# A change to a kernel

A Trainium2 kernel in raw Bass for eight cores. Each change is traced through the code before it is run; then its result is given, and at the end why.

## The inputs

From the reference program:

~~~python
kernel_name = 'mk_prb_d1_jaxref_1024_a08d0b'
def setup_inputs(seed: int = 0):
    np.random.seed(seed)
    _w = jnp.asarray
    def _L0_attn_setup():
        import jax, jax.numpy as jnp
        import numpy as np
        NUM_HEADS = 16
        PAD_ID = 0.0
        key = jax.random.key(seed)
        ks = jax.random.split(key, 9)
        B, T, C = (2, 2048, 1024)
        x = jax.random.normal(ks[0], (B, T, C), dtype=jnp.float32)
        lim = (6.0 / (C + C)) ** 0.5
        def w(k):
            return jax.random.uniform(k, (C, C), dtype=jnp.float32, minval=-lim, maxval=lim)
        def b(k):
            return jax.random.uniform(k, (C,), dtype=jnp.float32)
        return {'x': x, 'wq_w': w(ks[1]), 'wq_b': b(ks[2]), 'wk_w': w(ks[3]), 'wk_b': b(ks[4]), 'wv_w': w(ks[5]), 'wv_b': b(ks[6]), 'wo_w': w(ks[7]), 'wo_b': b(ks[8])}
    _L0_attn_in = _L0_attn_setup()
    def _L0_ffn_setup():
        import jax, jax.numpy as jnp
        import numpy as np
        B, S, D_MODEL, D_HIDDEN = (4, 2048, 1024, 4096)
        def act_quant(x):
            scale = 127.0 / jnp.clip(jnp.max(jnp.abs(x), axis=-1, keepdims=True), 1e-05)
            return jnp.clip(jnp.round(x * scale), -128, 127) / scale
        def weight_quant(w):
            scale = 1.0 / jnp.clip(jnp.mean(jnp.abs(w)), 1e-05)
            return jnp.clip(jnp.round(w * scale), -1, 1) / scale
        def bit_linear(x, w):
            xq = x + jax.lax.stop_gradient(act_quant(x) - x)
            wq = w + jax.lax.stop_gradient(weight_quant(w) - w)
            return jnp.einsum('bsd,hd->bsh', xq, wq)
        def depthwise_conv1d(x_bcl, w, b):
            y = jax.lax.conv_general_dilated(x_bcl, w, window_strides=(1,), padding=[(1, 1)], dimension_numbers=('NCH', 'OIH', 'NCH'), feature_group_count=x_bcl.shape[1])
            return y + b[None, :, None]
        key = jax.random.key(seed)
        ks = jax.random.split(key, 5)
        lim1 = 1.0 / np.sqrt(D_MODEL)
        lim2 = 1.0 / np.sqrt(D_HIDDEN)
        limc = 1.0 / np.sqrt(3.0)
        return {'x': jax.random.normal(ks[0], (B, S, D_MODEL), dtype=jnp.float32), 'w1': jax.random.uniform(ks[1], (D_HIDDEN, D_MODEL), jnp.float32, -lim1, lim1), 'conv_w': jax.random.uniform(ks[2], (D_HIDDEN, 1, 3), jnp.float32, -limc, limc), 'conv_b': jax.random.uniform(ks[3], (D_HIDDEN,), jnp.float32, -limc, limc), 'w2': jax.random.uniform(ks[4], (D_MODEL, D_HIDDEN), jnp.float32, -lim2, lim2)}
    _L0_ffn_in = _L0_ffn_setup()
    _d = {
        "L0_attn_x": _L0_attn_in["x"],
        "L0_attn_wq_w": _L0_attn_in["wq_w"],
        "L0_attn_wq_b": _L0_attn_in["wq_b"],
        "L0_attn_wk_w": _L0_attn_in["wk_w"],
        "L0_attn_wk_b": _L0_attn_in["wk_b"],
        "L0_attn_wv_w": _L0_attn_in["wv_w"],
        "L0_attn_wv_b": _L0_attn_in["wv_b"],
        "L0_attn_wo_w": _L0_attn_in["wo_w"],
        "L0_attn_wo_b": _L0_attn_in["wo_b"],
        "L0_ffn_w1": _L0_ffn_in["w1"],
        "L0_ffn_conv_w": _L0_ffn_in["conv_w"],
        "L0_ffn_conv_b": _L0_ffn_in["conv_b"],
        "L0_ffn_w2": _L0_ffn_in["w2"],
    }
    _x0 = _d["L0_attn_x"]
    _d["L0_attn_x"] = jax.random.normal(jax.random.fold_in(jax.random.key(seed), 1), (8, 2048, 1024), dtype=_x0.dtype)
    del _x0
    return _d
~~~

## The kernel

This version passes the check below. Parts that the changes do not touch are left out, as marked.

~~~python
import numpy as np
import ml_dtypes
from contextlib import ExitStack
import concourse.bass as bass
import concourse.mybir as mybir
from concourse.bass_utils import run_bass_kernel_spmd
from concourse.alu_op_type import AluOpType as OP
F32 = mybir.dt.float32
BF16 = mybir.dt.bfloat16
FP8 = mybir.dt.float8e4
AF = mybir.ActivationFunctionType
AX = mybir.AxisListType.X
T, C, H, DH, DF = 2048, 1024, 16, 64, 4096
NT = T // 128
NCH = C // 128
NJC = DF // 128
NHP = H // 2
QB = 512
NQB = T // QB
TBS = 512
NTB = T // TBS
M32 = 12582912.0
M64 = 6755399441055744.0
EPS = 1e-5
B0 = 20.0
W1CH = 32
W2CH = 32
NP = 5
NB1 = 4
def _build():
    nc = bass.Bass("TRN2", target_bir_lowering=False)
    def din(name, shape, dt=F32):
        return nc.dram_tensor(name, list(shape), dt, kind="ExternalInput").ap()
    x_d = din("x", (T, C))
    wq_d = din("wq_t", (8, 128, 1024)); wk_d = din("wk_t", (8, 128, 1024))
    wv_d = din("wv_t", (4, 128, 2048)); wo_d = din("wo_t", (C, C))
    w1_d = din("w1_t", (C, DF)); w2_d = din("w2_t", (DF, C))
    cw_d = din("cw", (128, 96)); cb_d = din("cb", (128, 32))
    bq_d = din("bq", (128, 8)); bk_d = din("bk", (128, 8))
    bv_d = din("bv", (128, 8)); bob_d = din("bob", (128, C))
# ... lines 41 to 43 left out
    out_d = nc.dram_tensor("out", [T, C], F32, kind="ExternalOutput").ap()
    w1q_d = nc.dram_tensor("w1q_stage", [NJC // 2, 128, 2048], FP8, kind="Internal").ap()
    w2q_d = nc.dram_tensor("w2q_stage", [NJC // 2, 128, 2048], FP8, kind="Internal").ap()
    res_d = nc.dram_tensor("res_stage", [T, C], F32, kind="Internal").ap()
    st = ExitStack()
    E = st.enter_context
    semn, cnt = {}, {}
    def sem(name):
        if name not in semn:
            semn[name] = E(nc.semaphore(name))
            cnt[name] = 0
        return semn[name]
    def inc(name, by=1):
        sem(name); cnt[name] += by
        return cnt[name]
    def val(name):
        sem(name); return cnt[name]
    identf = E(nc.sbuf_tensor("identf_s", [128, 128], F32))
    identb = E(nc.sbuf_tensor("identb_s", [128, 128], BF16))
    ones128 = E(nc.sbuf_tensor("ones128_s", [128, 128], F32))
    bqc = E(nc.sbuf_tensor("bqc", [128, 8], F32))
    bkc = E(nc.sbuf_tensor("bkc", [128, 8], F32))
    bvc = E(nc.sbuf_tensor("bvc", [128, 8], F32))
    cws = E(nc.sbuf_tensor("cws", [128, 96], F32))
    cwe = E(nc.sbuf_tensor("cwe_s", [128, 192], F32))
    cbc = E(nc.sbuf_tensor("cbc", [128, 32], F32))
    meff = E(nc.sbuf_tensor("meff", [128, 1], F32))
    meffneg = E(nc.sbuf_tensor("meffneg", [128, 1], F32))
    keep = E(nc.sbuf_tensor("keep", [128, 16], F32))
    negm = E(nc.sbuf_tensor("negm", [128, 16], F32))
    rstd = E(nc.sbuf_tensor("rstd", [128, 16], F32))
    mvar = E(nc.sbuf_tensor("mvar", [128, 2 * 16], F32))
    mvv = mvar.ap().rearrange("p (t k) -> p t k", k=2)
    vpe = E(nc.sbuf_tensor("vpe", [128, 16], F32))
    mhalf = E(nc.sbuf_tensor("mhalf", [128, 1], F32))
    shc = E(nc.sbuf_tensor("shc", [128, 16], F32))
    bst = E(nc.sbuf_tensor("bst", [128, 2 * 12], F32))
    wsum = E(nc.sbuf_tensor("wsum", [128, 2 * 32], F32))
    sw = E(nc.sbuf_tensor("sw", [128, 2], F32))
    mw = E(nc.sbuf_tensor("mw", [128, 2], F32))
    tiny = E(nc.sbuf_tensor("tiny", [128, 16], F32))
    mx4 = E(nc.sbuf_tensor("mx4", [128, 4], F32))
    rc4 = E(nc.sbuf_tensor("rc4", [128, 4], F32))
    rden = E(nc.sbuf_tensor("rden", [128, 8], F32))
    xqT = E(nc.sbuf_tensor("xqT", [128, NCH * 2048], BF16))
    xqTv = xqT.ap().rearrange("p (c t) -> p c t", c=NCH)
    att = ExitStack()
    A = att.enter_context
    xnT = A(nc.sbuf_tensor("xnT", [128, NCH * 2048], BF16))
    xnTv = xnT.ap().rearrange("p (c t) -> p c t", c=NCH)
    wv_sb = A(nc.sbuf_tensor("wv_sb", [128, 2 * 4096], BF16))
    wqk = A(nc.sbuf_tensor("wqk", [128, 4 * 1024], BF16))
    g_xh = nc.sbuf_tensor("xhead", [128, 8 * 1024], F32); xh = g_xh.__enter__()
    g_xh.__exit__(None, None, None)
    ctx = A(nc.sbuf_tensor("ctx", [128, NCH * 2048], BF16))
    ctxv = ctx.ap().rearrange("p (c t) -> p c t", c=NCH)
    strm = A(nc.sbuf_tensor("strm", [128, 4 * 1024], F32))
    g_z8 = nc.sbuf_tensor("z8", [128, 4 * 1024], FP8); z8 = g_z8.__enter__()
    g_z8.__exit__(None, None, None)
    qbuf = A(nc.sbuf_tensor("qbuf", [128, 2 * 1024], BF16))
    kT = A(nc.sbuf_tensor("kroll", [128, 2 * 2048], BF16))
    kTv = kT.ap().rearrange("p (s t) -> p s t", s=2)
    qT = A(nc.sbuf_tensor("qT", [128, 4 * 512], BF16))
    v_sb = A(nc.sbuf_tensor("v_sb", [128, NT * H * 65], BF16))
    v_v = v_sb.ap().rearrange("p (t h d) -> p t h d", t=NT, h=H)
    probs = A(nc.sbuf_tensor("probs", [128, NP * 1024], BF16))
    cn = A(nc.sbuf_tensor("cn", [128, 2 * 512], BF16))
    cnv = cn.ap().rearrange("p (s q d) -> p s q d", s=2, q=4)
    psV = A(nc.psum_tensor("psV", [128, 1024], F32))
    psQ = A(nc.psum_tensor("psQ", [128, 1024], F32))
    psS = A(nc.psum_tensor("psS", [128, 2048], F32))
    blk = E(nc.Block())
    def on(engname, fn):
        getattr(blk, engname)(fn)
    def w_src(ch):
        if ch < W1CH:
            r, h = ch // 4, ch % 4
            return w1_d[r * 128:(r + 1) * 128, h * 1024:(h + 1) * 1024]
        return w2_d[(ch - W1CH) * 128:(ch - W1CH + 1) * 128, :]
    NW = W1CH + W2CH
    NIT = NHP * NQB
    NSTEP = NIT * NT
    HS = NT - 6
    jobs = []
    head_after = {4: [("k", 0, 0)], 8: [("k", 0, 1)], 12: [("k", 0, 2)], 16: [("k", 0, 3)],
                  5: [("q", 0, 0)], 14: [("q", 1, 0)]}
    V_AT = (5, 6, 6, 7, 7, 8, 9, 9, 10, 10, 11, 12, 13, 14, 15, 16)
    for ti in range(NT):
        head_after.setdefault(V_AT[ti], []).append(("v", ti, 0))
    head_after = {i: head_after.get(i, []) for i in range(NT + 1)}
    for i in range(1, NT + 1):
        jobs += head_after[i]
    strm_items = []
    for n in range(NT):
        strm_items += [("w", ch) for ch in range(4 * n, 4 * n + 4)] + [("x", n)]
    strm_items.insert(strm_items.index(("x", NT - 1)), ("m", 0))
    strm_items += [("gap", 0)] + [("z", ch) for ch in range(NW)]
    part_us = {"w": [1.2], "x": [0.9, 1.2, 0.5, 1.8], "m": [0.3], "gap": [14.0],
               "z": [0.8, 0.8, 0.9]}
    evac_us = {"k": 0.75, "q": 0.75, "v": 0.5, "m": 1.0}
    norm_us = 1.3
    n_pieces = {"k": 8, "q": 8, "v": 8, "m": 1}
    last_piece = {k: n - 1 for k, n in n_pieces.items()}
    piece_cost = {"k": 1.0, "q": 1.0, "v": 0.55, "m": 0.5}
    evac_steps = {"k": 2, "q": 2, "v": 2, "m": 2}
    cap_full = [1.2, 2.4, 2.4, 0.6, 0.6] + [1.8] * 11
    cap_less = [1.0, 2.0, 2.0, 0.4, 0.4] + [1.2] * 11
    due = {}
    for it in range(NIT):
        hp, s0 = it // NQB, it * NT
        big = [("v", (2 * it + m) % NT, 1 + (2 * it + m) // NT) for m in range(2)
               if 2 * it + m < 3 * NT]
        if hp < NHP - 1:
            big.insert(0, ("k", hp + 1, it % NQB))
        if it < NIT - 2:
            big.insert(1 if it >= 4 else 0, ("q", it + 2, 0))
        for m, job in enumerate(big):
            due[job] = max(HS + 1, s0 + (0, 4, 8, 10)[m])
    def place_jobs():
        pieces = {i: [] for i in range(NSTEP)}
        wait_list = sorted(due, key=lambda jb: due[jb])
        free_at, last = [HS + 2, HS + 2], 1
        cur, nxt, credit = None, 0, 0
        for step in range(HS, NSTEP):
            cap = cap_full if step < 25 * NT else cap_less
            credit = min(credit + cap[step % NT], 2.3)
            while credit > 0.3:
                ready = [jb for jb in wait_list if due[jb] <= step]
                small = [jb for jb in ready if jb[0] == "m"]
                big = [jb for jb in ready if jb[0] in "kqv"]
                free = [b for b in (1 - last, last) if free_at[b] <= step]
                if cur is not None and small and n_pieces[cur[0]] - nxt >= 3 and (
                        free_at[1 - bank[cur]] <= step):
                    job, p, b = small[0], 0, 1 - bank[cur]
                elif cur is not None:
                    job, p, b = cur, nxt, bank[cur]
                elif free and ready:
                    job, p, b = (big or small)[0], 0, free[0]
                else:
                    break
                if p == 0:
                    wait_list.remove(job)
                    bank[job] = last = b
                pieces[step].append((job, p))
                credit -= piece_cost[job[0]]
                if p == n_pieces[job[0]] - 1:
                    free_at[b] = step + evac_steps[job[0]]
                    cur = None if job == cur else cur
                else:
                    cur, nxt = job, p + 1
        assert cur is None and not wait_list, (cur, wait_list)
        return pieces
    bank = {j: n % 2 for n, j in enumerate(jobs)}
    step_pieces = place_jobs()
    room = []
    for i in range(NSTEP):
        used = sum(evac_us[j[0]] for j, p in step_pieces[i] if p == last_piece[j[0]])
        used += norm_us if i % NT == 1 and i >= NT else 0
        room.append(1.1 - used)
    room_at, acc = [], 0.0
    for i in range(NSTEP):
        acc = max(0.0, acc + room[i]) if HS + 2 <= i < NSTEP - 40 else acc
        room_at.append(max(acc, room_at[-1] if i else 0.0))
    total_us = sum(sum(part_us[k]) for k, _ in strm_items)
    step_strm = {i: [] for i in range(NSTEP)}
    ready_m = 0
    acc = 0.0
    for kind, n in strm_items:
        for part, us in enumerate(part_us[kind]):
            pos = acc / total_us * room_at[-1]
            i = next(i for i in range(NSTEP) if room_at[i] > pos)
            if kind != "gap":
                step_strm[i].append((kind, n, part))
            if kind == "m":
                ready_m = i
            acc += us
    due[("m", 0, 0)] = ready_m + 4
    step_pieces = place_jobs()
    first_z = min(i for i in range(NSTEP) for e in step_strm[i] if e[0] == "z")
    done_at = {jb: step for step in range(NSTEP) for jb, p in step_pieces[step]}
    assert done_at[("m", 0, 0)] < first_z
    assert all(done_at[("q", it, 0)] < it * NT - 2 for it in range(2, NIT))
    assert all(done_at[("k", hp, b)] < hp * 64 + 4 * b - 2 for hp in range(1, NHP) for b in range(4))
    assert all(done_at[("v", ti, q)] < q * 128 + ti - 1 for q in range(1, 4) for ti in range(NT))
    step_jobs = {i: [j for j, p in step_pieces[i] if p == last_piece[j[0]]] for i in range(NSTEP)}
    for i in range(NSTEP):
        jobs += step_jobs[i]
    bank[("t", NIT - 1, 0)] = 1 - bank[jobs[-1]]
    jobs.append(("t", NIT - 1, 0))
    jidx = {j: n for n, j in enumerate(jobs)}
    prev_in_bank = {j: max((n for n, e in enumerate(jobs[:jidx[j]]) if bank[e] == bank[j]),
                           default=None) for j in jobs}
    NJOB = len(jobs)
    J_QKV = max(n for n, j in enumerate(jobs) if j[0] in "kqv") + 1
    T_DMA = 16 * (NT // 2)
    pv_at = {i: [] for i in range(HS, NSTEP + 1)}
    for g in range(HS - 1, NSTEP):
        late = {0: 2, 1: 1, 2: 1}.get(g % NT, 0)
        pv_at[g + 1 + late].append(g)
    def slot(j):
        n = bank[j]
        return psQ[:, n * 512:(n + 1) * 512]
    loads = [e for e in strm_items if e[0] in "wxz"]
    lidx = {e: n for n, e in enumerate(loads)}
    def strm_slot(e):
        b = lidx[e] % 4
        return strm[:, b * 1024:(b + 1) * 1024]
    def a_sync(q):
        for i in range(NT):
            b = i % 8
            if i >= 8:
# ... lines 255 to 270 left out
        def strm_load(n):
            kind, m = loads[n]
            b = n % 4
            if n >= 4:
                q.wait_ge(sem("sm_done"), n - 3)
            src = x_d[m * 128:(m + 1) * 128, :] if kind == "x" else w_src(m)
            q.dma_start(out=strm[:, b * 1024:(b + 1) * 1024],
                        in_=src).then_inc(sem(f"sm_l{b}"), 16)
            if n >= 4 and loads[n - 4][0] == "z":
                z_store(loads[n - 4][1])
        def xq_turn(n):
            q.wait_ge(sem("xq_w"), n + 1)
            q.dma_start_transpose(out=xqTv[:, :, n * 128:(n + 1) * 128],
                                  in_=qbuf[:, (n % 2) * 1024:(n % 2 + 1) * 1024]
                                  ).then_inc(sem(f"xq_t{n % 2}"), 16)
        def ctx_turn(it):
            hp, qb = it // NQB, it % NQB
            q.wait_ge(sem("cn_w"), 2 * (it + 1))
            q.dma_start_transpose(
                out=ctxv[:, hp, qb * 512:(qb + 1) * 512].rearrange("p (j t) -> p j t", j=4),
                in_=cn[:, (it % 2) * 512:(it % 2 + 1) * 512]
            ).then_inc(sem(f"ctx_t{it % 2}"), 16)
        for n in range(4):
            strm_load(n)
        for i in range(HS, NSTEP):
            it, st_ = divmod(i, NT)
            if st_ == 1 and 1 <= it:
                ctx_turn(it - 1)
            for kind, n, part in step_strm[i]:
                if part == len(part_us[kind]) - 1 and kind in "wxz":
                    if lidx[(kind, n)] + 4 < len(loads):
                        strm_load(lidx[(kind, n)] + 4)
# ... lines 303 to 307 left out
    WQST = 16 * (NW // 4)
    def a_gload(g):
# ... lines 310 to 342 left out
        for it in range(NIT - 1):
# ... lines 344 to 347 left out
            if qb == 1 and hp + 2 < NHP:
                o = (hp % 2) * 2048
                g.wait_ge(sem("pq_pe"), jidx[("k", hp, 3)] + 1)
                g.wait_ge(sem("pq_pe"), jidx[("q", 4 * hp + 3, 0)] + 1)
                g.dma_start(out=wqk[:, o + 1024:o + 2048], in_=wk_d[hp + 2]).then_inc(
                    sem(f"wk_l{hp % 2}"), 16)
# ... lines 354 to 357 left out
    def a_scalar_consts(s):
        s.dma_start(out=identb[:], in_=idb_d[:]).then_inc(sem("cstb"), 16)
        for dst, src in [(bqc[:], bq_d[:]), (bkc[:], bk_d[:])]:
            s.dma_start(out=dst, in_=src).then_inc(sem("cstq"), 16)
    on("scalar", a_scalar_consts)
    CST = 16 * 6
    def a_scalar(s):
        def tile_evac(i):
            for half in range(2):
                n = 2 * i + half
                s.wait_ge(sem("ln_t"), n + 1)
                s.activation(out=xnTv[:, 4 * half:4 * half + 4, i * 128:(i + 1) * 128],
                             in_=psS[:, 1024 + half * 512:1536 + half * 512].rearrange(
                                 "p (c t) -> p c t", c=4),
                             func=AF.Identity).then_inc(sem("ln_e"), 1)
        def exps(i):
            s.wait_ge(sem("p_s"), i + 1)
            if i >= NP:
                s.wait_ge(sem("p_pv"), i - NP + 1)
            b = 0 if i < HS else i % 2
            s.activation(out=probs[:, (i % NP) * 1024:(i % NP + 1) * 1024],
                         in_=psS[:, b * 1024:(b + 1) * 1024],
                         func=AF.Exp, scale=0.125, bias=-B0).then_inc(sem("p_e"), 1)
# ... lines 381 to 389 left out
    def a_tensor(t):
        t.wait_ge(sem("cstb"), 16)
        def tile_transpose(i):
            t.wait_ge(sem("ln_x"), i + 1)
            b = i % 2
            for half in range(2):
                if i >= 1:
                    t.wait_ge(sem("ln_e"), 2 * i + half - 1)
                for j in range(4):
                    c = 4 * half + j
                    o = 1024 + half * 512 + j * 128
                    mm = t.matmul(psS[:, o:o + 128],
                                  qbuf[:, b * 1024 + c * 128:b * 1024 + (c + 1) * 128],
                                  identb[:], start=True, stop=True)
                mm.then_inc(sem("ln_t"), 1)
        def piece(job, p):
            kind, a, b = job
            if p == 0 and prev_in_bank[job] is not None:
                t.wait_ge(sem("pq_ev"), prev_in_bank[job] + 1)
            ps = slot(job)
            if kind == "k":
                if p == 0:
                    t.wait_ge(sem(f"wk_l{a % 2}"), 16 * (a // 2 + 1))
                    if a == 0:
                        t.wait_ge(sem("ln_e"), 8 * (b + 1))
                o = (a % 2) * 2048 + 1024 + p * 128
                mm = t.matmul(ps, wqk[:, o:o + 128], xnTv[:, p, b * 512:(b + 1) * 512],
                              start=(p == 0), stop=(p == 7))
            elif kind == "q":
                hp, qb = a // NQB, a % NQB
                if p == 0:
                    t.wait_ge(sem(f"wq_l{hp % 2}"), 16 * (hp // 2 + 1))
                    if hp == 0:
                        t.wait_ge(sem("ln_e"), 8 * (qb + 1))
                o = (hp % 2) * 2048 + p * 128
                mm = t.matmul(ps, wqk[:, o:o + 128], xnTv[:, p, qb * 512:(qb + 1) * 512],
                              start=(p == 0), stop=(p == 7))
            elif kind == "v":
                if p == 0:
                    t.wait_ge(sem(f"wv_l{b}"), 16)
                    if b == 0:
                        t.wait_ge(sem("ln_e"), 2 * (a + 1))
                mm = t.matmul(ps[:, 0:256], xnTv[:, p, a * 128:(a + 1) * 128],
                              wv_sb[:, b * 2048 + p * 256:b * 2048 + (p + 1) * 256],
                              start=(p == 0), stop=(p == 7))
            else:
                t.wait_ge(sem("ws_r"), 1)
                mm = t.matmul(ps[:, 0:2], ones128[:], tiny[:, 2:4], start=True, stop=True)
            if p == last_piece[kind]:
                mm.then_inc(sem("pq_pe"), 1)
        def scores(g):
            it, kc = divmod(g, NT)
            hp = it // NQB
            if 1 <= g < HS:
                t.wait_ge(sem("p_e"), g)
            elif g == HS:
                t.wait_ge(sem("ln_e"), 2 * NT)
                t.wait_ge(sem("p_e"), HS)
            elif g > HS:
                t.wait_ge(sem("p_e"), g - 1)
            b = 0 if g < HS else g % 2
            if kc == 0:
                t.wait_ge(sem("pq_ev"), jidx[("q", it, 0)] + 1)
            if it % NQB == 0 and kc % 4 == 0:
                t.wait_ge(sem("pq_ev"), jidx[("k", hp, kc // 4)] + 1)
            for hh in range(2):
                rows = slice(64 * hh, 64 * hh + 64)
                mm = t.matmul(psS[:, b * 1024 + hh * 512:b * 1024 + (hh + 1) * 512],
                              kTv[rows, hp % 2, kc * 128:(kc + 1) * 128],
                              qT[rows, (it % 4) * 512:(it % 4 + 1) * 512],
                              start=True, stop=True)
            mm.then_inc(sem("p_s"), 1)
        def pv(g):
            it, kc = divmod(g, NT)
            hp = it // NQB
            t.wait_ge(sem("p_e"), g + 1)
            if it % NQB == 0:
                t.wait_ge(sem("pq_ev"), jidx[("v", kc, hp // 2)] + 1)
            for hh in range(2):
                if kc == 0 and it >= 1:
                    t.wait_ge(sem("cn_w"), 2 * (it - 1) + hh + 1)
                for qt in range(4):
                    o = (g % NP) * 1024 + hh * 512 + qt * 128
                    mm = t.matmul(psV[:, hh * 512 + qt * 65:hh * 512 + (qt + 1) * 65],
                                  probs[:, o:o + 128], v_v[:, kc, 2 * hp + hh, :],
                                  start=(kc == 0 and qt == 0), stop=(kc == NT - 1),
                                  skip_group_check=True)
            mm.then_inc(sem("p_pv"), 1)
        for i in range(NT + 1):
            if i < NT:
                tile_transpose(i)
            if i >= 8:
                pv(i - 8)
            for job in head_after[i]:
                for p in range(8):
                    piece(job, p)
            if i >= 6:
                scores(i - 6)
        for i in range(HS, NSTEP):
            if i + 1 < NSTEP:
                scores(i + 1)
            for job, p in step_pieces[i]:
                piece(job, p)
            for g in pv_at[i]:
                pv(g)
        for g in pv_at[NSTEP]:
            pv(g)
    on("tensor", a_tensor)
    def a_vector(v):
        v.memset(tiny[:, 4:5], 1.0).then_inc(sem("p0v"), 1)
        v.wait_ge(sem("p0v"), 1)
        v.tensor_scalar(tiny[:, 0:1], tiny[:, 4:5], 2.0 ** -30, 1.0,
                        OP.add, OP.subtract).then_inc(sem("p0v"), 1)
        v.wait_ge(sem("p0v"), 2)
        v.tensor_scalar(tiny[:, 1:2], tiny[:, 0:1], 2.0 ** 30, None,
                        OP.mult).then_inc(sem("p0v"), 1)
        v.wait_ge(sem("p0v"), 3)
        v.tensor_scalar(meff[:], tiny[:, 1:2], M64, M32,
                        OP.mult, OP.add).then_inc(sem("p0v"), 1)
# ... lines 509 to 512 left out
        def dep(instr):
            instr.then_inc(sem("dv"), 1)
            dv[0] += 1
        def stats(i):
            b = i % 8
            c = lambda j, k: bst[:, (i % 2) * 12 + j:(i % 2) * 12 + k]
            xt = xh[:, b * 1024:(b + 1) * 1024]
            v.wait_ge(sem(f"x_l{b}"), 16 * (i // 8 + 1))
            v.bn_stats(c(0, 6), xt[:, 0:512])
            dep(v.bn_stats(c(6, 12), xt[:, 512:1024]))
            v.wait_ge(sem("dv"), dv[0])
            dep(v.bn_aggr(mvar[:, 2 * i:2 * i + 2], c(0, 12)))
            v.wait_ge(sem("dv"), dv[0])
            v.tensor_scalar(keep[:, i:i + 1], xt[:, 0:1], mvar[:, 2 * i:2 * i + 1], 0.0,
                            OP.subtract, OP.not_equal).then_inc(sem("ln_v"), 1)
        def evac(job):
            kind, a, b = job
            ps = slot(job)
            v.wait_ge(sem("pq_pe"), jidx[job] + 1)
            if kind == "k":
                if a >= 2:
                    v.wait_ge(sem("p_s"), 64 * (a - 1))
                v.tensor_scalar(kTv[:, a % 2, b * 512:(b + 1) * 512], ps, bkc[:, a:a + 1], None,
                                OP.add).then_inc(sem("pq_ev"), 1)
            elif kind == "q":
                hp, o = a // NQB, (a % 4) * 512
                if a >= 4:
                    v.wait_ge(sem("p_s"), NT * (a - 3))
                v.tensor_scalar(qT[:, o:o + 512], ps, bqc[:, hp:hp + 1], None,
                                OP.add).then_inc(sem("pq_ev"), 1)
            elif kind == "v":
                ev = v.tensor_scalar(v_v[:, a, 4 * b:4 * b + 4, 0:64],
                                ps[:, 0:256].rearrange("p (h d) -> p h d", h=4),
                                keep[:, a:a + 1], None, OP.mult)
                if b == 0:
                    v.tensor_copy(v_v[:, a, :, 64:65],
                                  keep[:, a:a + 1].unsqueeze(1).to_broadcast([128, H, 1])
                                  ).then_inc(sem("pq_ev"), 1)
                else:
                    ev.then_inc(sem("pq_ev"), 1)
            elif kind == "t":
                hp, qb = a // NQB, a % NQB
                v.tensor_scalar(ctxv[:, hp, qb * 512:(qb + 1) * 512], ps, bvc[:, hp:hp + 1], None,
                                OP.add).then_inc(sem("pq_ev"), 1)
            else:
                v.tensor_scalar(mw[:], ps[:, 0:2], 1.0 / (C * DF), 1e-5,
                                OP.mult, OP.max).then_inc(sem("pq_ev"), 1)
                v.wait_ge(sem("pq_ev"), jidx[job] + 1)
                v.reciprocal(sw[:], mw[:])
                v.tensor_scalar(cws[:], cws[:], mw[:, 0:1], None, OP.mult)
                v.tensor_scalar(cwe[:], cwe[:], mw[:, 0:1], None,
                                OP.mult).then_inc(sem("wmv"), 1)
        def norm(it):
            s2 = it % 2
            v.wait_ge(sem("p_pv"), NT * (it + 1))
            if it >= 2:
                v.wait_ge(sem(f"ctx_t{it % 2}"), 16 * (it // 2))
            dep(v.reciprocal(rden[:].rearrange("p (h q) -> p h q", h=2),
                             psV.ap().rearrange("p (h c) -> p h c", h=2)[:, :, 64:260:65]))
            for hh in range(2):
                acc_v = psV[:, hh * 512:hh * 512 + 260].rearrange("p (q d) -> p q d", q=4)
                v.wait_ge(sem("dv"), dv[0])
                v.tensor_tensor(cnv[:, s2, :, hh * 64:(hh + 1) * 64], acc_v[:, :, 0:64],
                                rden[:, 4 * hh:4 * hh + 4].unsqueeze(2).to_broadcast([128, 4, 64]),
                                OP.mult).then_inc(sem("cn_w"), 1)
        def strm_wait(e):
            n = lidx[e]
            v.wait_ge(sem(f"sm_l{n % 4}"), 16 * (n // 4 + 1))
        def strm_task(kind, n, part):
            if kind == "w":
                strm_wait((kind, n))
                v.reduce_sum(wsum[:, n:n + 1], strm_slot((kind, n)), axis=AX,
                             apply_absolute_value=True).then_inc(sem("sm_done"), 1)
            elif kind == "x":
                xt = strm_slot((kind, n))
                if part == 0:
                    strm_wait((kind, n))
                    v.tensor_scalar(xt, xt, negm[:, n:n + 1], rstd[:, n:n + 1],
                                    OP.add, OP.mult).then_inc(sem("xq_a"), 1)
                elif part == 1:
                    v.wait_ge(sem("xq_a"), 2 * n + 1)
                    dep(v.reduce_max(tiny[:, 5:6], xt, axis=AX, apply_absolute_value=True))
                elif part == 2:
                    v.wait_ge(sem("dv"), dv[0])
                    dep(v.tensor_scalar(tiny[:, 7:8], tiny[:, 5:6], 1e-5, 1.0 / 127.0,
                                        OP.max, OP.mult))
                    v.wait_ge(sem("dv"), dv[0])
                    dep(v.reciprocal(tiny[:, 9:10], tiny[:, 7:8]))
                else:
                    v.wait_ge(sem("dv"), dv[0])
                    v.tensor_scalar(xt, xt, tiny[:, 9:10], meff[:, 0:1],
                                    OP.mult, OP.add).then_inc(sem("xq_a"), 1)
                    v.wait_ge(sem("xq_a"), 2 * n + 2)
                    if n < 2:
                        v.wait_ge(sem("ln_t"), 2 * NT)
                    else:
                        v.wait_ge(sem(f"xq_t{n % 2}"), 16 * (n // 2))
                    xqv = v.tensor_scalar(qbuf[:, (n % 2) * 1024:(n % 2 + 1) * 1024], xt,
                                          meffneg[:, 0:1], tiny[:, 7:8], OP.add, OP.mult)
                    xqv.then_inc(sem("xq_w"), 1)
                    v.engine_nop().then_inc(sem("sm_done"), 1)
            elif kind == "m":
                v.wait_ge(sem("sm_done"), lidx[("w", NW - 1)] + 1)
                v.reduce_sum(tiny[:, 2:3], wsum[:, 0:W1CH], axis=AX)
                v.reduce_sum(tiny[:, 3:4], wsum[:, W1CH:NW], axis=AX).then_inc(sem("ws_r"), 1)
            else:
                wt = strm_slot((kind, n))
                if part == 0:
                    strm_wait((kind, n))
                    v.wait_ge(sem("wmv"), 1)
                    sc = sw[:, 0:1] if n < W1CH else sw[:, 1:2]
                    v.tensor_scalar(wt, wt, sc, 1.0, OP.mult, OP.min).then_inc(sem("wz"), 1)
                elif part == 1:
                    v.wait_ge(sem("wz"), 2 * n + 1)
                    v.tensor_scalar(wt, wt, -1.0, meff[:, 0:1],
                                    OP.max, OP.add).then_inc(sem("wz"), 1)
                else:
                    v.wait_ge(sem("wz"), 2 * n + 2)
                    if n < 4:
                        v.wait_ge(sem("xq_t0"), T_DMA)
                        v.wait_ge(sem("xq_t1"), T_DMA)
                    else:
                        v.wait_ge(sem(f"wqst{n % 4}"), 16 * (n // 4))
                    v.tensor_scalar(z8[:, (n % 4) * 1024:(n % 4 + 1) * 1024], wt,
                                    meffneg[:, 0:1], None, OP.add, saturate=False).then_inc(
                                        sem("wqv"), 1)
                    v.engine_nop().then_inc(sem("sm_done"), 1)
        for i in range(NT + 4):
            if i < NT:
                stats(i)
            if i == 3:
                v.wait_ge(sem("cstq"), 16 * 2)
            if 3 <= i:
                for job in head_after[i - 3]:
                    evac(job)
        v.wait_ge(sem("cst"), CST)
        for i in range(HS, NSTEP):
            it, s = divmod(i, NT)
            if s == 1 and it >= 1:
                norm(it - 1)
            for kind, n, part in step_strm[i]:
                strm_task(kind, n, part)
            for job in step_jobs[i]:
                evac(job)
        norm(NIT - 1)
        evac(("t", NIT - 1, 0))
    on("vector", a_vector)
    att.close()
    psA = E(nc.psum_tensor("psA", [128, 2048], F32))
    psC = E(nc.psum_tensor("psC", [128, 1536], F32))
    psX = E(nc.psum_tensor("psX", [128, 512], F32))
    NHR = 52
    NHQ = 4
    NB2 = 6
    LAG = 7
    LAG_END = 10
    NPAIR = (NTB - 1) * NJC
    NM2 = NPAIR + NJC
    R_END = NPAIR - LAG_END
    step_at, nr = {}, 0
    for g in range(NJC + LAG, NTB * NJC):
        if g // NJC < NTB - 1 or g % NJC not in (25, 27, 29):
            step_at[g] = nr
            nr += 1
    assert nr == R_END
    step_at[NTB * NJC] = R_END
    NPT = 12
    m1_after = [range(2 + (5 * ti + 1) // 2, 2 + (5 * ti + 6) // 2) for ti in range(NPT)]
    assert m1_after[NPT - 1].stop == NJC
    g_wo = nc.sbuf_tensor("wo_bf", [128, 8 * 1024], BF16); wo_bf = g_wo.__enter__()
    g_wo.__exit__(None, None, None)
    hq = E(nc.sbuf_tensor("hq", [128, NHQ * 512], BF16))
    w2q_sb = E(nc.sbuf_tensor("w2q_sb", [128, NB2 * 2048], FP8))
    xarea = E(nc.sbuf_tensor("xarea", [128, 4 * 1024], F32))
# ... lines 687 to 689 left out
    w1q_sb = E(nc.sbuf_tensor("w1q_sb", [128, NB1 * 2048], FP8))
    ab = E(nc.sbuf_tensor("ab", [128, 4 * 512], F32))
    u_sb = E(nc.sbuf_tensor("u_sb", [128, 3 * 512], F32))
    shb_sb = E(nc.sbuf_tensor("shb_sb", [128, 512], F32))
    h_act = E(nc.sbuf_tensor("h_act", [128, NHR * 512], F32))
    amw = E(nc.sbuf_tensor("amw", [128, 2 * 512], F32))
    dg = amw[:, 512:1024]
    edge = E(nc.sbuf_tensor("edge", [128, NJC * 6], F32))
    def mbank(g):
        return psC[:, (g % 3) * 512:(g % 3) * 512 + 512]
    def gbank(k, j):
        if k == 2 * NTB - 1:
            return psX[:, 0:512] if j == 3 else psC[:, j * 512:(j + 1) * 512]
        return psA[:, j * 512:(j + 1) * 512]
    def h_slot(g):
        return (g + 16) % NHR
    def h_unit(r):
        if r >= NPAIR:
            o = h_slot(r) * 512
            return h_act[:, o:o + 512]
        tb, half, p = r // 32, (r % 32) // 16, r % 16
        o = h_slot(tb * NJC + 2 * p) * 512
        return h_act[:, o:o + 1024].rearrange("p (j t) -> p j t", j=2)[
            :, :, half * 256:(half + 1) * 256]
    def shb_unit(r):
        if r >= NPAIR:
            return shb_sb[:]
        half = (r % 32) // 16
        return shb_sb[:, half * 256:(half + 1) * 256].unsqueeze(1).to_broadcast([128, 2, 256])
    def hq_unit(r):
        o = (r % NHQ) * 512
        if r >= NPAIR:
            return hq[:, o:o + 512]
        return hq[:, o:o + 512].rearrange("p (j t) -> p j t", j=2)
    def w2_load_of(r):
        return r if r < NPAIR else NPAIR + (r - NPAIR) // 2
    def w2_step_after(n):
        return n + 1 if n < NPAIR else NPAIR + 2 * (n - NPAIR) + 2
    NW2 = NPAIR + NJC // 2
    def p5_gload(g):
        g.wait_ge(sem("pq_pe"), J_QKV)
        for cc in range(NCH):
            g.dma_start(out=wo_bf[:, cc * 1024:(cc + 1) * 1024],
                        in_=wo_d[cc * 128:(cc + 1) * 128, :]).then_inc(sem("pj_wo"), 16)
            inc("pj_wo", 16)
    on("gpsimd", a_gload)
    PJWO = val("pj_wo")
    def p5_gpsimd(g):
# ... lines 738 to 744 left out
        for r in range(NM2):
            g.wait_ge(sem("f_chs"), min(r // NJC, NTB - 1) + 1)
            if r >= 2:
                g.wait_ge(sem("f_q"), r - 1)
            g.tensor_tensor(h_unit(r), h_unit(r), shb_unit(r), OP.mult).then_inc(sem("f_qa"), 1)
    on("gpsimd", p5_gpsimd)
    def p5_scalar(s):
# ... lines 752 to 780 left out
        def silu_one(tb, jc):
            g = tb * NJC + jc
            s.wait_ge(sem("f_cv"), g + 1)
            if g >= NHR:
                tp, jp = divmod(g - NHR, NJC)
                s.wait_ge(sem("f_q"), 32 * tp + 16 + jp // 2 + 1)
            o = h_slot(g) * 512
            s.activation(out=h_act[:, o:o + 512], in_=u_sb[:, (g % 3) * 512:(g % 3 + 1) * 512],
                         func=AF.Silu, bias=cbc[:, jc:jc + 1]).then_inc(sem("f_si"), 1)
        def abs_one(tb, jc):
            g = tb * NJC + jc
            s.wait_ge(sem("f_si"), g + 1)
            if g >= 4:
                s.wait_ge(sem("f_am"), g // 2 - 1)
            o = h_slot(g) * 512
            s.activation(out=ab[:, (g % 4) * 512:(g % 4 + 1) * 512], in_=h_act[:, o:o + 512],
                         func=AF.Abs).then_inc(sem("f_ab"), 1)
        def scale_rows(tb):
            s.wait_ge(sem("f_chb"), tb + 1)
            if tb >= 1:
                s.wait_ge(sem("f_qa"), tb * NJC)
            s.activation(out=shb_sb[:], in_=psX[:, 0:512],
                         func=AF.Identity).then_inc(sem("f_chs"), 1)
        NG = NTB * NJC
# ... lines 805 to 816 left out
    def p5_tensor(t):
        def proj(ti):
            for co in range(2):
                n = ti * 2 + co
                if n >= 4:
                    t.wait_ge(sem("pj_ev"), n - 3)
                for cc in range(NCH):
                    mm = t.matmul(psA[:, (n % 4) * 512:(n % 4) * 512 + 512],
                                  ctxv[:, cc, ti * 128:(ti + 1) * 128],
                                  wo_bf[:, cc * 1024 + co * 512:cc * 1024 + (co + 1) * 512],
                                  start=(cc == 0), stop=(cc == NCH - 1))
                mm.then_inc(sem("pj_o"), 1)
# ... lines 829 to 850 left out
        def mm2_one(k, r, j, jc, col):
            o = (r % NHQ) * 512 + col
            w = (w2_load_of(r) % NB2) * 2048 + (jc % 2) * 1024 + (j % 2) * 512
            return t.matmul(gbank(k, j), hq[:, o:o + 128], w2q_sb[:, w:w + 512],
                            start=(jc == 0), stop=(jc == NJC - 1))
        def w2_wait(r):
            n = w2_load_of(r)
            t.wait_ge(sem(f"f_w2l{n % NB2}"), 16 * (n // NB2 + 1))
# ... lines 859 to 875 left out
        def chain_max(tb):
            t.wait_ge(sem("f_cha"), tb + 1)
            if tb >= 1:
                t.wait_ge(sem("f_chs"), tb)
            for j in range(4):
                mm = t.transpose(psX[:, j * 128:(j + 1) * 128],
                                 amw[:, j * 128:(j + 1) * 128], identf[:])
            mm.then_inc(sem("f_cht"), 1)
        def chain_rows(tb):
            t.wait_ge(sem("f_chd"), 4 * (tb + 1))
            for j in range(4):
                mm = t.matmul(psX[:, j * 128:(j + 1) * 128], ones128[:],
                              dg[:, j * 128:(j + 1) * 128], start=True, stop=True)
            mm.then_inc(sem("f_chb"), 1)
        t.wait_ge(sem("p_e"), NSTEP)
        t.wait_ge(sem("xq_t0"), T_DMA)
        t.wait_ge(sem("xq_t1"), T_DMA)
        mm1(0, 0)
        j_t = ("t", NIT - 1, 0)
        t.wait_ge(sem("pq_ev"), jidx[j_t] - 1)
        t.wait_ge(sem("cn_w"), 2 * NIT)
        for j in range(4):
            mm = t.matmul(slot(j_t)[:, j * 128:(j + 1) * 128], cnv[:, (NIT - 1) % 2, j, :],
                          identb[:], start=True, stop=True)
        mm.then_inc(sem("pq_pe"), 1)
        mm1(0, 1)
        t.wait_ge(sem("pq_ev"), NJOB)
        t.wait_ge(sem("ctx_b"), NIT - 1)
        t.wait_ge(sem("pj_wo"), PJWO)
# ... lines 905 to 966 left out
        def evac(ti):
            b = ti % 3
            for co in range(2):
                n = ti * 2 + co
                v.wait_ge(sem("pj_o"), n + 1)
                v.wait_ge(sem("pj_xb"), ti + 1)
                dst = xb[:, b * 1024 + co * 512:b * 1024 + (co + 1) * 512]
                v.tensor_tensor(dst, psA[:, (n % 4) * 512:(n % 4) * 512 + 512], dst,
                                OP.add).then_inc(sem("pj_ev"), 1)
        def conv(tb, jc):
            g = tb * NJC + jc
            ub = g % 3
            ps = mbank(g)
            ua = u_sb[:, ub * 512:(ub + 1) * 512]
            v.wait_ge(sem("f_c1"), g + 1)
            v.scalar_tensor_tensor(ua[:, 1:512], ps[:, 0:511], cws[:, jc * 3:jc * 3 + 1],
                                   ua[:, 1:512], OP.mult, OP.add).then_inc(sem("f_o2"), 1)
            v.wait_ge(sem("f_o2"), g + 1)
            v.scalar_tensor_tensor(ua[:, 0:511], ps[:, 1:512], cws[:, jc * 3 + 2:jc * 3 + 3],
                                   ua[:, 0:511], OP.mult, OP.add).then_inc(sem("f_cv"), 1)
        def amax(tb, p):
            n = tb * 16 + p
            v.wait_ge(sem("f_ab"), 2 * n + 2)
            pair = ab[:, (n % 2) * 1024:(n % 2 + 1) * 1024]
            if p == 0:
                if tb >= 1:
                    v.wait_ge(sem("f_chb"), tb)
                v.tensor_copy(amw[:], pair).then_inc(sem("f_am"), 1)
            else:
                v.wait_ge(sem("f_am"), n)
                v.tensor_tensor(amw[:], amw[:], pair, OP.max).then_inc(sem("f_am"), 1)
        def amax_fold(tb):
            v.wait_ge(sem("f_am"), 16 * tb + 16)
            v.tensor_tensor(amw[:, 0:512], amw[:, 0:512], amw[:, 512:1024],
                            OP.max).then_inc(sem("f_cha"), 1)
# ... lines 1002 to 1015 left out
        def rnd(r):
            v.wait_ge(sem("f_qa"), r + 1)
            if r >= NHQ:
                v.wait_ge(sem("f_m2"), r - NHQ + 1)
            v.tensor_scalar(hq_unit(r), h_unit(r), meff[:, 0:1], meffneg[:, 0:1],
                            OP.add, OP.add).then_inc(sem("f_q"), 1)
# ... lines 1022 to 1037 left out
        def edges(jc):
            v.wait_ge(sem("f_m1"), jc + 1)
            v.tensor_tensor(edge[:, jc * 6:jc * 6 + 6], psX[:, jc * 6:jc * 6 + 6],
                            cwe[:, jc * 6:jc * 6 + 6], OP.mult).then_inc(sem("f_e"), 1)
# ... lines 1042 to 1087 left out
        def x_load(ti):
            b = ti % 3
            if ti >= 3:
                q.wait_ge(sem(f"pj_st{b}"), 16 * (ti // 3))
            q.dma_start(out=xb[:, b * 1024:(b + 1) * 1024],
                        in_=x_d[ti * 128:(ti + 1) * 128, :]).then_inc(sem(f"pj_xl{b}"), 16)
        def res_store(ti):
            b = ti % 3
            q.wait_ge(sem("pj_ev"), 2 * ti + 2)
            q.dma_start(out=res_d[ti * 128:(ti + 1) * 128, :],
                        in_=xb[:, b * 1024:(b + 1) * 1024]).then_inc(sem(f"pj_st{b}"), 16)
            inc(f"pj_st{b}", 16)
        def w1_load(n):
            b = n % NB1
            if n >= NB1:
                q.wait_ge(sem("f_m1"), 2 * (n - NB1) + 2)
            q.dma_start(out=w1q_sb[:, b * 2048:(b + 1) * 2048],
                        in_=w1q_d[n % (NJC // 2)]).then_inc(sem(f"f_w1l{b}"), 16)
        def w2_load(n):
            if n >= NB2:
                q.wait_ge(sem("f_m2"), w2_step_after(n - NB2))
            q.dma_start(out=w2q_sb[:, (n % NB2) * 2048:(n % NB2 + 1) * 2048],
                        in_=w2q_d[n % 16]).then_inc(sem(f"f_w2l{n % NB2}"), 16)
        def xr_load(k):
            for m in range(2):
                b = (k % 2) * 2 + m
                if k >= 2:
                    q.wait_ge(sem(f"f_st{b}"), 16 * (k // 2))
                ti = 2 * k + m
                q.dma_start(out=xo[:, b * 1024:(b + 1) * 1024],
                            in_=res_d[ti * 128:(ti + 1) * 128, :]).then_inc(sem(f"f_xl{b}"), 16)
        def out_store(k):
            for m in range(2):
                b = (k % 2) * 2 + m
                ti = 2 * k + m
                q.wait_ge(sem("f_fin"), 4 * k + 2 * m + 2)
                q.dma_start(out=out_d[ti * 128:(ti + 1) * 128, :],
                            in_=xo[:, b * 1024:(b + 1) * 1024]).then_inc(sem(f"f_st{b}"), 16)
                inc(f"f_st{b}", 16)
# ... lines 1127 to 1179 left out
_NC_CACHE = [None]
def kernel(L0_attn_x, L0_attn_wq_w, L0_attn_wq_b, L0_attn_wk_w, L0_attn_wk_b,
# ... lines 1182 to 1185 left out
    def colswizzle(w, nb, bw):
        wt = np.asarray(w, dtype=np.float32).T
        return np.ascontiguousarray(
            wt.reshape(8, 128, nb, bw).transpose(2, 1, 0, 3).reshape(nb, 128, 8 * bw))
# ... lines 1190 to 1201 left out
    cwe = f32(np.tile(cw.reshape(128, 32, 3)[:, :, (0, 2)], (1, 1, 3)).reshape(128, 192))
# ... lines 1203 to 1217 left out
~~~

## The check

Each version is built for the chip and then run in the instruction-level simulator with its race detector on. The run must end, and the outputs must be finite and agree with the reference within bounds. A version can fail by a data race, a semaphore race, a deadlock, NaN or inf, wrong values, a read of memory that it has not written, or a refusal by the build. The simulator fills memory that was never written with NaN and refuses most reads of bytes that still belong to an earlier tile.

## Change 1, to the kernel above

~~~diff
--- before.py
+++ after.py
@@ -25,7 +25,7 @@
 B0 = 20.0
 W1CH = 32
 W2CH = 32
-NP = 5
+NP = 6
 NB1 = 4
 def _build():
     nc = bass.Bass("TRN2", target_bir_lowering=False)
@@ -138,16 +138,16 @@
         strm_items += [("w", ch) for ch in range(4 * n, 4 * n + 4)] + [("x", n)]
     strm_items.insert(strm_items.index(("x", NT - 1)), ("m", 0))
     strm_items += [("gap", 0)] + [("z", ch) for ch in range(NW)]
-    part_us = {"w": [1.2], "x": [0.9, 1.2, 0.5, 1.8], "m": [0.3], "gap": [14.0],
+    part_us = {"w": [1.4], "x": [0.9, 1.2, 0.5, 1.8], "m": [0.3], "gap": [14.0],
                "z": [0.8, 0.8, 0.9]}
     evac_us = {"k": 0.75, "q": 0.75, "v": 0.5, "m": 1.0}
     norm_us = 1.3
     n_pieces = {"k": 8, "q": 8, "v": 8, "m": 1}
     last_piece = {k: n - 1 for k, n in n_pieces.items()}
-    piece_cost = {"k": 1.0, "q": 1.0, "v": 0.55, "m": 0.5}
+    piece_cost = {"k": 1.0, "q": 1.0, "v": 0.5, "m": 0.5}
     evac_steps = {"k": 2, "q": 2, "v": 2, "m": 2}
-    cap_full = [1.2, 2.4, 2.4, 0.6, 0.6] + [1.8] * 11
-    cap_less = [1.0, 2.0, 2.0, 0.4, 0.4] + [1.2] * 11
+    cap_full = [3.3, 5.3, 0.7] + [3.3] * 5
+    cap_less = [2.2, 3.4, 0.5] + [2.2] * 5
     due = {}
     for it in range(NIT):
         hp, s0 = it // NQB, it * NT
@@ -164,9 +164,9 @@
         wait_list = sorted(due, key=lambda jb: due[jb])
         free_at, last = [HS + 2, HS + 2], 1
         cur, nxt, credit = None, 0, 0
-        for step in range(HS, NSTEP):
-            cap = cap_full if step < 25 * NT else cap_less
-            credit = min(credit + cap[step % NT], 2.3)
+        for step in range(HS, NSTEP, 2):
+            cap = (cap_full if step < 25 * NT else cap_less)[step % NT // 2]
+            credit = min(credit + cap, cap + 0.6)
             while credit > 0.3:
                 ready = [jb for jb in wait_list if due[jb] <= step]
                 small = [jb for jb in ready if jb[0] == "m"]
@@ -198,7 +198,7 @@
     room = []
     for i in range(NSTEP):
         used = sum(evac_us[j[0]] for j, p in step_pieces[i] if p == last_piece[j[0]])
-        used += norm_us if i % NT == 1 and i >= NT else 0
+        used += norm_us if i % NT == 0 and i >= NT else 0
         room.append(1.1 - used)
     room_at, acc = [], 0.0
     for i in range(NSTEP):
@@ -236,10 +236,12 @@
     NJOB = len(jobs)
     J_QKV = max(n for n, j in enumerate(jobs) if j[0] in "kqv") + 1
     T_DMA = 16 * (NT // 2)
-    pv_at = {i: [] for i in range(HS, NSTEP + 1)}
-    for g in range(HS - 1, NSTEP):
-        late = {0: 2, 1: 1, 2: 1}.get(g % NT, 0)
-        pv_at[g + 1 + late].append(g)
+    pv_rows, pv_full = {}, {}
+    for n in range(HS // 2 + 1, NSTEP // 2):
+        g = 2 * n
+        lag = {2: (), 4: (4, 2)}.get(g % NT, (2,))
+        pv_rows[n] = [g - d for d in lag if g - d > HS - 1]
+        pv_full[n] = [g - d + 1 for d in lag if g - d + 1 > HS - 1]
     def slot(j):
         n = bank[j]
         return psQ[:, n * 512:(n + 1) * 512]
@@ -459,41 +461,66 @@
                               qT[rows, (it % 4) * 512:(it % 4 + 1) * 512],
                               start=True, stop=True)
             mm.then_inc(sem("p_s"), 1)
-        def pv(g):
+        def pv_waits(g):
             it, kc = divmod(g, NT)
-            hp = it // NQB
             t.wait_ge(sem("p_e"), g + 1)
             if it % NQB == 0:
-                t.wait_ge(sem("pq_ev"), jidx[("v", kc, hp // 2)] + 1)
+                t.wait_ge(sem("pq_ev"), jidx[("v", kc, it // NQB // 2)] + 1)
+            if kc == 0 and it >= 1:
+                t.wait_ge(sem("cn_w"), 2 * it)
+        def pv_one(g, rows, hh, qt, first):
+            it, kc = divmod(g, NT)
+            o = (g % NP) * 1024 + hh * 512 + qt * 128
+            return t.matmul(psV[:, hh * 512 + qt * 65:hh * 512 + (qt + 1) * 65],
+                            probs[rows, o:o + 128], v_v[rows, kc, 2 * (it // NQB) + hh, :],
+                            start=(kc == 0 and qt == 0 and first), stop=(kc == NT - 1),
+                            skip_group_check=True)
+        def pv_half(g, cross):
+            if not cross:
+                pv_waits(g)
+            for qt in range(4):
+                for rg in range(2):
+                    mm = pv_one(g, slice(64 * rg, 64 * rg + 64), rg ^ cross, qt, not cross)
+            return mm
+        def pv_whole(g):
+            pv_waits(g)
             for hh in range(2):
-                if kc == 0 and it >= 1:
-                    t.wait_ge(sem("cn_w"), 2 * (it - 1) + hh + 1)
                 for qt in range(4):
-                    o = (g % NP) * 1024 + hh * 512 + qt * 128
-                    mm = t.matmul(psV[:, hh * 512 + qt * 65:hh * 512 + (qt + 1) * 65],
-                                  probs[:, o:o + 128], v_v[:, kc, 2 * hp + hh, :],
-                                  start=(kc == 0 and qt == 0), stop=(kc == NT - 1),
-                                  skip_group_check=True)
+                    mm = pv_one(g, slice(0, 128), hh, qt, True)
             mm.then_inc(sem("p_pv"), 1)
         for i in range(NT + 1):
             if i < NT:
                 tile_transpose(i)
             if i >= 8:
-                pv(i - 8)
+                pv_whole(i - 8)
             for job in head_after[i]:
                 for p in range(8):
                     piece(job, p)
             if i >= 6:
                 scores(i - 6)
-        for i in range(HS, NSTEP):
-            if i + 1 < NSTEP:
-                scores(i + 1)
-            for job, p in step_pieces[i]:
+        scores(HS + 1)
+        pv_whole(HS - 1)
+        for job, p in step_pieces[HS]:
+            piece(job, p)
+        halves = 0
+        for n in range(HS // 2 + 1, NSTEP // 2):
+            scores(2 * n)
+            for g in pv_rows[n]:
+                mm = pv_half(g, 0)
+            if pv_rows[n]:
+                mm.then_inc(sem("pv_h"), 1)
+                halves += 1
+            scores(2 * n + 1)
+            if pv_rows[n]:
+                t.wait_ge(sem("pv_h"), halves)
+            for g in pv_rows[n]:
+                pv_half(g, 1).then_inc(sem("p_pv"), 1)
+            for g in pv_full[n]:
+                pv_whole(g)
+            for job, p in step_pieces[2 * n]:
                 piece(job, p)
-            for g in pv_at[i]:
-                pv(g)
-        for g in pv_at[NSTEP]:
-            pv(g)
+        pv_whole(NSTEP - 2)
+        pv_whole(NSTEP - 1)
     on("tensor", a_tensor)
     def a_vector(v):
         v.memset(tiny[:, 4:5], 1.0).then_inc(sem("p0v"), 1)
@@ -648,10 +675,10 @@
         v.wait_ge(sem("cst"), CST)
         for i in range(HS, NSTEP):
             it, s = divmod(i, NT)
-            if s == 1 and it >= 1:
-                norm(it - 1)
             for kind, n, part in step_strm[i]:
                 strm_task(kind, n, part)
+            if s == 0 and it >= 1:
+                norm(it - 1)
             for job in step_jobs[i]:
                 evac(job)
         norm(NIT - 1)
~~~

### Trace

1. The hunks in order.
 - NP goes from 5 to 6: probs grows from 10240 to 12288 bytes per partition.
 - Scheduler constants change, with caps per pair of steps.
 - place_jobs now visits only even steps.
 - norm's room cost moves to i % NT == 0.
 - pv_at becomes pv_rows/pv_full.
 - PE: pv splits into pv_half (64-row matmuls into psV, new semaphore pv_h) and pv_whole; the main loop goes by pairs.
 - Vector: norm runs at s == 0, after the strm tasks.

2. Space: does it fit? Constants up to rden come to about 3612 bytes. With xqT 32768 that is 36380, xnT 69148, wv_sb 85532, wqk 93724, ctx 126492, strm 142876, qbuf 146972, kT 155164, qT 159260, v_sb (33280) 192540, probs 204828, cn 206876. The usable size on the Trainium skill's SBUF page is about 208 KiB, 212992. About 6 KB is left.

3. Moving cn by 2048 bytes changes what the FFN tensors overlay. From the end of xqT, v_sb ends at 156160, probs now ends at 168448 and cn at 170496. The FFN sizes printed put amw at 163840–167936 and edge at 167936–168704 (lines 687 to 689 left out; xarea is taken to be divided there). Edge now covers the end of probs slot 5 and the first 256 bytes of cn, slot 0. Can ctx_turn(30), a DMA reading cn slot 0, still be in flight? Those 256 bytes are edge bytes 512 and up, so jc >= 21. The waiting line for them is `v.wait_ge(sem("f_m1"), jc + 1)`, and PE issues only mm1(0,0) and mm1(0,1) before `t.wait_ge(sem("ctx_b"), NIT - 1)`. The producer of ctx_b is left out, but its count covers ctx turns 0..30. Probs readers end before norm(31), which waits p_pv >= 512 and precedes edges on Vector. Cn slot 1, read by the last "t" matmuls, no longer meets edge.

4. Coverage of PV. HS = 10. The head does pv_whole(0..8), then pv_whole(9). n=6 (g=12): rows [10], full [11]. n=7: 12, 13. n=8 (g=16): 14, 15. n=9 (g=18): none. n=10 (g=20): rows [16, 18], full [17, 19]. n=11: 20, 21. n=255 (g=510): 508, 509; then 510 and 511. Every g occurs once. Scores: the head reaches 10, then 11, then 12..511.

5. Accumulation flags. At g=16, the uncrossed half: row group 0 writes psV bank 0, row group 1 writes bank 1; qt == 0 with first=True starts each bank once. Columns qt 1..3 find clear bits and overwrite. The half of g=18 adds. The crossed half has first=False and adds; 17 and 19 follow. For it=0, g=0 runs whole. Only one start reaches each bank per it, so the sums are complete.

6. Row tiles in one PSUM bank: can rows 0–63 and rows 64–127 write bank 0 together? The Trainium skill's PSUM page says different row tiles must not access one bank at once. Inside an uncrossed half, each bank has one row group; likewise for both g in `pv_rows[10]`. The crossing swaps them, and `t.wait_ge(sem("pv_h"), halves)` stands between; pv_h is incremented by the last uncrossed matmul, and matmuls complete in program order. After the cross comes pv_whole, K=128, occupying all row groups, so it cannot run beside a 64-row tile; the next uncrossed half comes after it. pv_full is nonempty whenever pv_rows is.

7. Increment order of p_pv at n=10: 16, 18, 17, 19. exps(23) writes slot 5, last read by 17, under `p_pv >= 18`; that count is reached when 18 finishes, not 17. Is this a data race? exps also waits `p_s >= 24`, raised by scores(23), issued in n=11 after pv_whole(17) and pv_whole(19). In-order PE completion (the Trainium skill's TensorE page) puts the read before the write. exps(22), slot 4, waits count 17: 16 done. exps(24), slot 0, waits 19: 18 done. The pair permutes only within one it, so norm's NT*(it+1) count is exact. All increments come from one ordered engine.

8. psV against norm. pv_waits for kc == 0 takes `cn_w >= 2*it`, both heads, before any half. Crossed halves need no new wait, as the uncrossed call for the same g took p_e, v and cn_w. norm(0) reads after count 16, which pv_whole(15) supplies.

9. Deadlock around norm. Vector step 16 runs strm tasks, then norm(0), needing PE n=8. PE pieces up to step 14 need evacs up to step 12 or so, already passed on Vector. PE reaches pv_half(16) in n=10, after norm(0) can run. exps: scores(20) needs exp(18), p_pv >= 13; 16 are done. exp(21) needs 16; exp(22) needs 17, supplied by g=16 in n=10, whose p_e waits stop at 20. Sync: ctx_turn(it-1) stands at step 16it+1; loads for strm tasks at step 16it are issued no later than step 16it, before it. No cycle.

10. Placement asserts. Per it the load is k 8 + q 8 + two v at 4 = 24 against 25.8; later 16 against 17.1. q(2): due 11; step 12 has credit 3.9 (four pieces), step 14 three, step 16 the last; done 16 < 30. Then q(3) needs 32 of 33 by step 30 (< 46). v(15,1), due 122, needs 192 in total; about 187.8 is supplied by step 126 and the rest by about step 130, < 142. k(hp+1,3) has 26 steps. The 14 us gap spans over a dozen steps while m is due at ready_m + 4, so m before first_z is likely, though not computed exactly. Step results stay even, so `free_at = step + 2` fits the next trip.

11. Evac order. step_jobs are built from the same final placement, and jidx from them, so pq_pe and pq_ev counts match PE issue order: PE runs step_pieces[2n] for n >= 6 and step 10 before. Piece-start waits use prev_in_bank. In q's evac, `p_s >= NT*(a-3)` with q(a) due no earlier than 16(a-2) is already met by PE.

12. Operand legality: probs[64:128] with v_v[64:128] start both operands at partition 64, like the scores' `rows`; output is 128 partitions by 65 columns inside one bank.

13. Left out and not judged: parts of a_sync, a_gload, a_scalar and the p5 blocks.

14. Forecast: no fault was found. The riskiest access is exps(23) overwriting slot 5 with the permuted p_pv count, closed by `s.wait_ge(sem("p_s"), i + 1)`; next is the row-tile swap, closed by the pv_h wait. Remaining risk lies in the placement asserts and in how the detector treats mixed row tiles. The version should pass.

Verdict before the run: it passes the check (chance of passing: 80 in 100).

### Result

The version failed with a data race.

~~~text
PsumBankConflict: PSUM bank conflict (core 0): PE WRITE(psV) and the earlier PE WRITE(psV) both use PSUM bank 0, partitions 0-31, and nothing orders them: the earlier instruction is PE instruction #428 and engine PE is only synchronized with PE instructions through #418. PSUM collision: two Tensor Engine matmuls from different row tiles (stationary operands at SBUF partitions 64 and 0, tiling mode 64x128) write the same PSUM bank quadrant (partitions 0-127 and 0-127) without ordering. The PE array runs different row tiles of one tiling mode concurrently; on trn2 this is NRT error 1004 (PSUM_COLLISION) at 4 or more fp32 columns per matmul and silently wrong sums at 1-2 columns.
Prior Instruction I-2759 :  PE Matmult out=[dt.float32@psV_set+195:[[1024, 128], [1, 65]]] in=[dt.bfloat16@v_sb_set+1075360:[[16640, 64], [1, 65]], dt.bfloat16@probs_set+397696:[[6144, 64], [1, 128]]] start_tensor_calc=False stop_tensor_calc=False tile_size=(64, 128) tile_position=(64, 0)  update:S[p_pv]++1
Current Instruction I-2782 :  PE Matmult out=[dt.float32@psV_set:[[1024, 128], [1, 65]]] in=[dt.bfloat16@v_sb_set+12480:[[16640, 64], [1, 65]], dt.bfloat16@probs_set:[[6144, 64], [1, 128]]] start_tensor_calc=False stop_tensor_calc=False tile_size=(64, 128) tile_position=(0, 0) 
~~~

## Trying a fix

The prior matmul, #428, writes `psV` at +195 from rows 64–127. Its offsets give `g` = 10, head 0, `qt` 3: the last matmul of `pv_half(10, 1)`, which raises `p_pv`. The current one reads `probs` slot 0 and `v_sb` block 12 from rows 0–63: the first of `pv_half(12, 0)`. Both write bank 0 from different row tiles. PE's last own wait, `pv_h`, reaches #418, the end of `pv_half(10, 0)`; two score matmuls and eight crossed ones make #428. The `pv_whole(11)` between them, on which step 6 relied, supplies no synchronization. The new `pv_half` loop guards only uncrossed to crossed. Every return to uncrossed needs a completion wait, best placed before the `pv_rows[n]` loop. All lower `g` have been issued by then, so the `p_pv` count is `pv_rows[n][0]`: 12, 14, 16, 20.

~~~diff
--- before.py
+++ after.py
@@ -506,4 +506,6 @@
         for n in range(HS // 2 + 1, NSTEP // 2):
             scores(2 * n)
+            if pv_rows[n]:
+                t.wait_ge(sem("p_pv"), pv_rows[n][0])
             for g in pv_rows[n]:
                 mm = pv_half(g, 0)
~~~

The wait covers every earlier crossed and whole PV before row tiles swap back, while `pv_h` keeps the other swap. Its count is raised only by PE matmuls already issued: 10 at `n` = 6, 16 at `n` = 10, 20 at `n` = 11, so it cannot deadlock. Within `pv_rows[10]` the bank assignment does not change. No space or increment changes. What remains is a fault hidden later, in the slot reuse of `probs` or the moved overlays. Chance of passing: 87 in 100.

The patched version passed the check.

The run confirms that the wait on `p_pv` orders the swap back; the patched version was not run on a chip. It waits for more than the swap back requires: count 12 at `n` = 7 includes `pv_whole(11)`, where 11 already covers `pv_half(10, 1)`. "Every return to uncrossed needs a completion wait" is too wide: at `kc == 0`, as for `g` = 16, `cn_w` already reaches it through `norm`, which waits for 16 counts of `p_pv`.

## Why change 1 failed

The rule that decides comes from the message and the Trainium skill's PSUM page: different row tiles of one tiling mode must not write one PSUM bank quadrant without a synchronisation. Queue order is not one. Before the change each PV matmul took all 128 rows, so `psV` had no two row tiles to keep apart.

On a chip the harm is unclear (not run): whether the whole-array matmuls between separate the tiles is not settled here.

The trace in hindsight. Step 6 went wrong. It checked the swap inside a pair and then closed the swap back with "occupying all row groups, so it cannot run beside a 64-row tile; the next uncrossed half comes after it". That a K=128 matmul orders two row tiles was assumed. The PSUM page leaves that synchronisation to software.

The other waits of `pv_waits(12)` could have been followed too: `p_e` >= 13 reaches back to scores(12), and the `pq_ev` wait to a job of the head. Both are older than the crossed half of g=10.

Step 14 repeated the error with "the row-tile swap, closed by the pv_h wait": that wait closes only the swap inside a pair. It named mixed row tiles as a remaining risk but did not follow it. Step 10 left the order of m and first_z uncomputed, and its 26 steps for k(hp+1,3) are 22 for hp = 0, where q is placed first and k is due at 52 against 74. The patched version leaves the placement as it was and passed.

To carry over. When matmuls from different row tiles of one tiling mode write one PSUM bank quadrant, list every change of row tile on each bank, the one over the loop's back edge included, and require an explicit drain or a semaphore wait that covers the last writer of the other row tile, directly or through another engine's wait, as `cn_w` does through `norm`; whole-array matmuls issued between did not count as ordering here.
